# A change to a kernel

A Trainium2 kernel in raw Bass. Each change is traced through the code before it is run; then its result is given, and at the end why.

## The inputs

From the reference program:

~~~python
kernel_name = 'mk_prb_d1_jaxref_r4_e43d69'
_drawn_inputs = setup_inputs
def setup_inputs(seed: int=0):
    np.random.seed(seed)
    _w = jnp.asarray
    def _L0_attn_setup():
        import jax, jax.numpy as jnp
        import numpy as np
        import math
        D_MODEL = 256
        NUM_HEADS = 16
        D_HEAD = D_MODEL // NUM_HEADS
        N_FREQ = D_HEAD // 2 + 1
        COMPRESSION_RATIO = 0.5
        def _spectral_filter(t, mask):
            tf = jnp.fft.rfft(t, axis=-1)
            tf = tf * mask
            return jnp.fft.irfft(tf, n=t.shape[-1], axis=-1).astype(t.dtype)
        key = jax.random.key(seed)
        k_x, k_qkv, k_out, k_b, k_m = jax.random.split(key, 5)
        B, S = (2, 512)
        x = jax.random.normal(k_x, (B, S, D_MODEL), dtype=jnp.float32)
        w_qkv = jax.random.normal(k_qkv, (D_MODEL, 3 * D_MODEL), dtype=jnp.float32) / math.sqrt(D_MODEL)
        w_out = jax.random.normal(k_out, (D_MODEL, D_MODEL), dtype=jnp.float32) / math.sqrt(D_MODEL)
        b_out = jax.random.normal(k_b, (D_MODEL,), dtype=jnp.float32) * 0.01
        init_logit = math.log(COMPRESSION_RATIO / (1.0 - COMPRESSION_RATIO))
        mask_logits = init_logit + 0.1 * jax.random.normal(k_m, (N_FREQ,), dtype=jnp.float32)
        return {'x': x, 'w_qkv': w_qkv, 'w_out': w_out, 'b_out': b_out, 'mask_logits': mask_logits}
    _L0_attn_in = _L0_attn_setup()
    def _L0_ffn_setup():
        import jax, jax.numpy as jnp
        import numpy as np
        import math
        BETA = 0.9
        THRESHOLD = 1.0
        NUM_STEPS = 5
        ALPHA = 2.0
        @jax.custom_vjp
        def spike_fn(u):
            return (u > 0).astype(u.dtype)
        def _spike_fwd(u):
            return (spike_fn(u), u)
        def _spike_bwd(u, g):
            s = jnp.pi / 2.0 * ALPHA * u
            return (g * (ALPHA / 2.0) / (1.0 + s * s),)
        spike_fn.defvjp(_spike_fwd, _spike_bwd)
        key = jax.random.key(seed)
        k1, k2, k3 = jax.random.split(key, 3)
        n_embd = 256
        x = jax.random.normal(k1, (4, 512, n_embd), dtype=jnp.float32)
        W_fc = jax.random.normal(k2, (4 * n_embd, n_embd), dtype=jnp.float32) / math.sqrt(n_embd)
        W_proj = jax.random.normal(k3, (n_embd, 4 * n_embd), dtype=jnp.float32) / math.sqrt(4 * n_embd)
        return {'x': x, 'W_fc': W_fc, 'W_proj': W_proj}
    _L0_ffn_in = _L0_ffn_setup()
    _d = {'L0_attn_x': _L0_attn_in['x'], 'L0_attn_w_qkv': _L0_attn_in['w_qkv'], 'L0_attn_w_out': _L0_attn_in['w_out'], 'L0_attn_b_out': _L0_attn_in['b_out'], 'L0_attn_mask_logits': _L0_attn_in['mask_logits'], 'L0_ffn_W_fc': _L0_ffn_in['W_fc'], 'L0_ffn_W_proj': _L0_ffn_in['W_proj']}
    _x0 = _d['L0_attn_x']
    _d['L0_attn_x'] = jax.random.normal(jax.random.fold_in(jax.random.key(seed), 1), (2, 2048, 256), dtype=_x0.dtype)
    del _x0
    return _d
def setup_inputs(seed=0):
    import zlib
    import numpy as np
    out = dict(_drawn_inputs(seed))
    spreads = {}
    factors = {'L0_attn_b_out': 7.009, 'L0_attn_mask_logits': 35.705}
    for name, (base, spread) in spreads.items():
        noise = np.random.default_rng([zlib.crc32(name.encode()), seed]).standard_normal(out[name].shape)
        drawn = base * np.exp(spread * noise) if base else spread * noise
        out[name] = jnp.asarray(drawn.astype(out[name].dtype))
    for name, factor in factors.items():
        out[name] = (out[name] * factor).astype(out[name].dtype)
    return out
~~~

## The kernel

This version passes the check below. Parts that the changes do not touch are left out, as marked.

~~~python
from contextlib import ExitStack
import numpy as np
import concourse.bass as bass
from concourse import mybir
P = 128
B, S, D = 2, 2048, 256
H, DH = 16, 16
F = 4 * D
NF = DH // 2 + 1
TOK = B * S
KC = D // P
NT = TOK // P
TB = S // P
BLK = 512
NB = TOK // BLK
KT = BLK // P
QB = 2 * H * DH // P
FC = F // P
HALF = S // 2
UNITS = 2 * TB
STEPS = 2 * TB
LEAD = 8
FIRST_MAX = 2 * (UNITS - LEAD)
ALONE = STEPS * (B * H - 1) + LEAD
LAG = 2
PRESETS = 7
WARM = 10
FIRST = 6
PS = 4
QK_BANKS = 2
USES = 3
KEYS = 4 * 16
QUERIES = 4 * 16
SHIFT = 8 * 16
SIDE = 4 * DH
SPIKES = 5
AFTER_COPY = (2, 10, 26)
END_EARLY = [t for t in range(NB) if t % 4 < 3]
END_LATE = [t for t in range(NB) if t % 4 == 3]
END_ORDER = END_EARLY + END_LATE
END_PIECES = (slice(0, 2), slice(2, 3), slice(3, 4))
BETA = 0.9
EPS = 1e-5
SCALE = float(DH) ** -0.5
F32 = mybir.dt.float32
F32R = mybir.dt.float32r
BF16 = mybir.dt.bfloat16
ALU = mybir.AluOpType
ACT = mybir.ActivationFunctionType
AX = mybir.AxisListType.X
def build(nc, x, wqk, wv, wout, bout, logits, wfc, wproj, dft, eye, out):
    with ExitStack() as ctx:
        def sb(name, shape, dt=F32):
            return ctx.enter_context(nc.sbuf_tensor(name, shape, dt))
        def sem(name):
            return ctx.enter_context(nc.semaphore(name))
        qk_dram = nc.dram_tensor("qk_scratch", [2, H, DH, 2, TOK], F32, kind="Internal").ap()
        xnT = sb("xnT", [P, KC, TOK])
        v_all = sb("v_all", [P, NT, D])
        attnT = sb("attnT", [P, KC, TOK])
        counts = sb("counts", [P, NT, D], BF16)
        qst = [sb(f"qst{i}", [P, S], F32R) for i in range(2)]
        kst = [sb(f"kst{i}", [P, S], F32R) for i in range(2)]
        shift_rows = sb("shift_rows", [P, S], F32R)
        ones = sb("ones", [P, P], F32R)
        probs = sb("probs", [P, PS, HALF])
        vst = [sb(f"vst{i}", [P, TB, 32]) for i in range(2)]
        wfc_sb = sb("wfc_sb", [P, KC, F])
        wproj_sb = sb("wproj_sb", [P, FC, D])
        wout_sb = sb("wout_sb", [P, KC, D])
        bout_sb = sb("bout_sb", [P, D])
        ident = sb("ident", [P, P])
        relu_sb = sb("relu_sb", [P, FC, P])
        hid_sb = sb("hid_sb", [P, FC, P])
        y_sb = sb("y_sb", [P, D])
        lif = sb("lif", [P, 7, D])
        o_sb = sb("o_sb", [P, 2, TB // 2, 32])
        o_scaled = sb("o_scaled", [P, TB // 2, 32])
        o_turned = [sb(f"o_turned{i}", [P, D]) for i in range(2)]
        pmax = sb("pmax", [P, TB, 4])
        half_sb = sb("half_sb", [P, BLK])
        nmax = sb("nmax", [P, 8])
        shift = sb("shift", [P, 32])
        shiftT = sb("shiftT", [P, 32])
        rden = sb("rden", [P, TB // 2])
        stats = sb("stats", [P, KT, 6])
        meanvar = sb("meanvar", [P, KT, 2])
        rstd = sb("rstd", [P, 5, KT])
        carrier = sb("carrier", [P, 2])
        filt = sb("filt", [P, 4])
        x_in = attnT[:, 0, 0:2 * KT * D].rearrange("p (b k d) -> p b k d", b=2, k=KT)
        x_norm = attnT[:, 0, 2 * KT * D:4 * KT * D].rearrange("p (b k d) -> p b k d", b=2, k=KT)
        xb = probs[:, 0:2, :].rearrange("p b (c t) -> p b c t", c=KC)
        hilo = [[t.rearrange("p (c t) -> p c t", c=2) for t in
                 (probs[:, 2, :], probs[:, 3, :], relu_sb[:, :, :].rearrange("p f t -> p (f t)"),
                  hid_sb[:, :, :].rearrange("p f t -> p (f t)"))],
                [attnT[:, 1, w * HALF:(w + 1) * HALF].rearrange("p (c t) -> p c t", c=2) for w in range(QB)]]
        early = counts[:, :, :].bitcast(F32).rearrange("p a b -> p (a b)")
        dft_sb, gated_sb, filter_sb = (early[:, k * P:(k + 1) * P] for k in range(3))
# ... lines 100 to 108 left out
        ring = ctx.enter_context(nc.psum_tensor("ring", [P, 3, HALF], F32))
        banks = ctx.enter_context(nc.psum_tensor("banks", [P, 2, BLK], F32))
        po, misc = banks[:, 0, :], banks[:, 1, :]
        even_slot, max_slot, odd_slot = (ring[:, k, :] for k in range(3))
        def first_part(n):
            if n < 2 * TB:
                return n % TB // 2, n // TB * 2 + n % 2
            return TB // 2 + (n - 2 * TB) // 2, n % 2
        def late_copy(g):
            return FIRST < g < ALONE and g % STEPS in AFTER_COPY
        places = {}
        for g in range(0, STEPS * B * H, 2):
# ... lines 121 to 129 left out
        def copies_until(g):
            return sum(late_copy(k) for k in range(0, g + 1, 2))
        def score_slot(g):
            return ring[:, places[g - g % 2][1 + g % 2], :]
        def unit_slot(g):
            return ring[:, places[g - g % 2][0], :]
        def unit_of(s):
            turn, at = divmod((s - LEAD) % UNITS, TB)
            return turn * TB // 2 + at % (TB // 2), at // (TB // 2)
        mx = max_slot.rearrange("p (c e) -> p c e", c=2)
        proj_end = [ring[:, k, :].rearrange("p (k d) -> p k d", k=KT) for k in range(3)]
# ... lines 141 to 174 left out
        half_taken = sem("half_taken")
        half_max = sem("half_max")
# ... lines 177 to 180 left out
        max_step = sem("max_step")
# ... lines 182 to 209 left out
        def use(i, k):
            return USES * i + 2 + k
        DOWN, UP_A, UP_B = range(USES)
        def end_place(t, k):
            return proj_end[(t + (t == NB - 1 and k == KT - 1)) % 3]
        def qk_psum(t, w):
            return mx[:, w - QK_BANKS, :] if t < 5 and w >= QK_BANKS else banks[:, w % QK_BANKS, :]
        block = ctx.enter_context(nc.Block())
        @block.sync
        def _(sp):
# ... lines 220 to 225 left out
            def store_block(t):
                for w in range(QB):
                    g = w % 2
                    sp.wait_ge(lo_done, QB * t + w + 1 + QK_BANKS)
                    for part in range(2):
                        dst = qk_dram[w // 2, g * 8:(g + 1) * 8, :, part, t * BLK:(t + 1) * BLK].rearrange("h d t -> (h d) t")
                        sp.dma_start(dst, hilo[t % 2][w][:, part, :]).then_inc(stored[w][t % 2], 16)
            def load_keys(h, b, piece):
                cols, tok = (slice(at + piece * HALF, at + (piece + 1) * HALF) for at in (0, b * S))
                keys = qk_dram[1, h, :, :, tok].rearrange("d r t -> (d r) t")
                for group in range(4):
                    sp.dma_start(kst[b][group * 2 * DH:(group + 1) * 2 * DH, cols].bitcast(F32),
                                 keys).then_inc(keys_in[b][piece], 16)
            def load_queries(h, b, piece):
                cols, tok = (slice(at + piece * HALF, at + (piece + 1) * HALF) for at in (0, b * S))
                for side in range(2):
                    for part in range(2):
                        r = side * SIDE + part * 2 * DH
                        queries = qk_dram[0, h, :, part:part + 1, tok].broadcast_to([DH, 2, HALF])
                        sp.dma_start(qst[b][r:r + 2 * DH, cols].bitcast(F32), queries).then_inc(queries_in[b][piece], 16)
            def store_shift(n, half):
                sp.wait_ge(shift_turned, n + 1)
                cols = slice(half * HALF, (half + 1) * HALF)
                for side in range(2):
                    dst = shift_rows[side * SIDE:side * SIDE + 2, cols].rearrange("r (t j q) -> r t j q", j=4, q=32)
                    for j in range(4):
                        sp.dma_start(dst[:, :, j, :].bitcast(F32), shiftT[32 * j:32 * j + 16, :]).then_inc(shift_in, 16)
            def move_output(i, half):
                n, h, b = 2 * i + half, i // 2, i % 2
                sp.wait_ge(out_turned, n + 1)
                row, col = h * DH % P, b * S + half * HALF
                dst = attnT[row:row + DH, h * DH // P, col:col + HALF].rearrange("e (t j q) -> e t j q", j=4, q=32)
                for j in range(4):
                    src = o_turned[half][32 * j:32 * j + DH, :].rearrange("e (t q) -> e t q", q=32)
                    sp.dma_start(dst[:, :, j, :], src).then_inc(out_moved[b][half], 16)
            def wait_stored(times):
                for w in range(QB):
                    for k in range(2):
                        sp.wait_ge(stored[w][k], 32 * times)
# ... lines 265 to 280 left out
            def head(h, b, last=False):
                i = 2 * h + b
                if i and not last:
                    sp.wait_ge(exp_done, STEPS * i + 2)
                    load_keys(h + b, 1 - b, 1)
                store_shift(2 * i + 1, 1)
                if i:
                    move_output(i - 1, 1)
                if i and not last:
                    load_queries(h + b, 1 - b, 1)
                if h < H - 1:
                    sp.wait_ge(exp_done, STEPS * i + TB + 2)
                    load_queries(h + 1, b, 0)
                if last:
                    sp.wait_ge(misc_full, use(i - 1, UP_B) + 1)
                    for t in END_LATE:
                        sp.dma_start(ends[t], x_blocks[t]).then_inc(end_x[t], 16)
                if not last:
                    store_shift(2 * i + 2, 0)
                move_output(i, 0)
                if h < H - 1:
                    sp.wait_ge(exp_done, STEPS * i + TB + TB // 2 + 2)
                    load_keys(h + 1, b, 0)
# ... lines 304 to 320 left out
        def _(pool):
# ... lines 322 to 345 left out
            def stage_v(h, b, after):
                pool.wait_ge(pv_done, after)
                pool.tensor_copy(vst[b][:, :, 0:DH],
                                 v_all[:, b * TB:(b + 1) * TB, bass.ds(h * DH, DH)]).then_inc(vst_ready, 1)
# ... lines 350 to 352 left out
            LIF_LINKS = 4 * (SPIKES - 1) + 2
            def square(tile, part, k):
                c = slice(part * FC // 2, (part + 1) * FC // 2)
                pool.wait_ge(misc_taken, use(tile - 1, k) + 1)
                pool.tensor_tensor(hid_sb[:, c], relu_sb[:, c], relu_sb[:, c], ALU.mult).then_inc(squared, 1)
            square(0, 0, UP_A)
            def head(h, b, last=False):
                i = 2 * h + b
                if not last:
                    stage_v(h + b, 1 - b, STEPS * i + PS)
                square(i, 1, UP_B)
                n = LIF_LINKS * i
                pool.wait_ge(misc_taken, use(i, DOWN) + 1)
                pool.tensor_tensor(acc, zeros, zeros, ALU.add)
                pool.tensor_scalar(spks[0], y_sb[:], 1.0, None, ALU.is_gt)
                pool.tensor_scalar(decayed, y_sb[:], BETA, None, ALU.mult).then_inc(lif_step, 1)
                for step in range(1, SPIKES):
                    pool.wait_ge(lif_step, n + 1)
                    pool.tensor_tensor(upd, decayed, y_sb[:], ALU.add).then_inc(lif_step, 1)
                    pool.wait_ge(lif_step, n + 2)
                    pool.tensor_tensor(mem, upd, spks[(step + 1) % 2], ALU.subtract).then_inc(lif_step, 1)
                    pool.wait_ge(lif_step, n + 3)
                    pool.tensor_tensor(acc, acc, spks[(step + 1) % 2], ALU.add).then_inc(lif_step, 1)
                    pool.tensor_scalar(spks[step % 2], mem, 1.0, None, ALU.is_gt)
                    pool.tensor_scalar(decayed, mem, BETA, None, ALU.mult).then_inc(lif_step, 1)
                    n += 4
                pool.wait_ge(lif_step, n + 1)
                pool.tensor_tensor(acc, acc, spks[(SPIKES - 1) % 2], ALU.add).then_inc(lif_step, 1)
                pool.wait_ge(lif_step, n + 2)
                pool.tensor_tensor(carrier[:, 1:2], zeros[:, 0:1], zeros[:, 0:1], ALU.add)
                pool.tensor_copy(counts[:, bass.ds(i, 1), :].rearrange("p a d -> p (a d)"), acc).then_inc(lif_done, 1)
                if not last:
                    square(i + 1, 0, UP_A)
            for h in range(H - 1):
# ... lines 387 to 391 left out
        def _(act):
# ... lines 393 to 396 left out
            def deviation(t):
                act.wait_ge(var_ready, t + 1)
                act.activation(rstd[:, 1, :], rstd[:, 0, :], ACT.Sqrt).then_inc(std_ready, 1)
            def take_transposed(t, p):
                act.wait_ge(tr_done, t + 1 + 2)
                act.wait_ge(xnt_copied, t + 1)
                act.activation(xb[:, p], even_slot.rearrange("p (c e) -> p c e", c=KC),
                               ACT.Copy).then_inc(xb_ready, 1)
            def load_x(t):
                act.wait_ge(ln_done, t - 1)
                act.dma_start(x_in[:, t % 2], x_blocks[t]).then_inc(x_landed[t % 2], 16)
            def take_high(t, w):
                act.wait_ge(qk_ready, QB * t + w + 1)
                if t > 1:
                    act.wait_ge(stored[w][t % 2], 32 * (t // 2))
                act.activation(hilo[t % 2][w][:, 0, :].bitcast(F32R), qk_psum(t, w), ACT.Copy).then_inc(hi_ready, 1)
            def take_v(t):
                act.wait_ge(v_ready, t + 1)
                act.activation(v_all[:, bass.ds(t * KT, KT), :], odd_slot.rearrange("p (k d) -> p k d", k=KT),
                               ACT.Copy).then_inc(v_taken, 1)
# ... lines 417 to 428 left out
                        load_x(t + 3)
                    if t == 4 and w == 1:
                        deviation(6)
                if t < NB - 1:
                    take_transposed(t + 1, (t + 1) % 2)
                if t < 4:
                    deviation(t + 2)
                if t == 4:
                    deviation(7)
                    act.activation(filt[:, 1:2], filt[:, 0:1], ACT.Exp)
                take_v(t)
            def exponentials(g, s):
                act.wait_ge(score_ready, g + 1)
                act.wait_ge(pv_done, g + 1)
                act.activation(probs[:, s % PS, :], score_slot(g), ACT.Exp, scale=SCALE).then_inc(exp_done, 1)
            def take_half(p):
                act.wait_ge(half_ready, p + 1)
                act.wait_ge(half_max, p)
                act.activation(half_sb[:], unit_slot(2 * p)[:, BLK:2 * BLK], ACT.Copy).then_inc(half_taken, 1)
            def take_up(tile, part, k):
                act.wait_ge(misc_full, use(tile - 1, k) + 1)
                act.wait_ge(squared, 2 * tile + part + 1)
                act.activation(relu_sb[:, part * FC // 2:(part + 1) * FC // 2, :],
                               misc.rearrange("p (f t) -> p f t", f=FC // 2), ACT.Relu).then_inc(misc_taken, 1)
            def head(h, b, last=False):
                i = 2 * h + b
                for s in range(FIRST, STEPS + FIRST):
                    if s % 2 == 0 and (s < LEAD or not last):
                        take_half((STEPS * i + s) // 2)
                    if s == 9:
                        take_up(i, 1, UP_B)
                    if s == 25:
                        act.wait_ge(misc_full, use(i, DOWN) + 1)
                        act.wait_ge(lif_done, i + 1)
                        act.activation(y_sb[:], misc[:, 0:D], ACT.Copy).then_inc(misc_taken, 1)
                    if s == 33 and not last:
                        take_up(i + 1, 0, UP_A)
                    if s < STEPS or not last:
                        exponentials(STEPS * i + s, s)
            act.wait_ge(xnt_copied, NB + 2)
            for s in range(FIRST):
                if s % 2 == 0:
                    take_half(s // 2)
                if s in (2, 3):
                    act.wait_ge(stored[s - 2][0], 32 * (NB // 2))
                if s == 1:
                    for w in (2, 3):
                        act.wait_ge(stored[w][0], 32 * (NB // 2))
                    take_up(0, 0, UP_A)
                exponentials(s, s)
            for h in range(H - 1):
                for b in range(B):
                    head(h, b)
            head(H - 1, 0)
            head(H - 1, 1, last=True)
        @block.tensor
        def _(pe):
            def transpose_block(t, p):
                pe.wait_ge(ln_done, t + 1)
                for c in range(KC):
                    for k in range(KT):
                        mm = pe.transpose(even_slot[:, c * BLK + k * P:c * BLK + (k + 1) * P],
                                          x_norm[:, p, k, c * P:(c + 1) * P], ident[:])
                mm.then_inc(tr_done, 1)
            def make_filter():
                pe.wait_ge(filt_dve, 3)
                pe.matmul(odd_slot[:, 0:P], dft_sb, gated_sb, start=True, stop=True).then_inc(filter_done, 1)
            def fold_filter(w):
                pe.wait_ge(filter_taken, 1)
                pe.wait_ge(wqk_in, 16)
                for c in range(KC):
                    mm = pe.matmul(max_slot[:, c * BLK + w * P:c * BLK + (w + 1) * P],
                                   wqk_raw[:, w, c * P:(c + 1) * P], filter_sb,
                                   start=True, stop=True)
                if w == QB - 1:
                    mm.then_inc(fold_done, 1)
            def first_max(n):
                (tile, chunk), c = first_part(n), n % 2
                pe.wait_ge(mx_taken, n + 1)
                if n < 2:
                    pe.wait_ge(lo_done, QB * 4 + QK_BANKS + n + 1 + QK_BANKS)
                if n in (0, TB):
                    pe.wait_ge(keys_in[0][n // TB], KEYS)
                if n in (0, 2 * TB):
                    pe.wait_ge(queries_in[0][n // (2 * TB)], QUERIES)
                pe.matmul(mx[:, c, :], qst[0][:, tile * P:(tile + 1) * P], kst[0][:, chunk * BLK:(chunk + 1) * BLK],
                          start=True, stop=True).then_inc(mx_ready, 1)
            def project_qk(t, p, n=None):
                pe.wait_ge(xb_ready, t + 1)
                for w in range(QB):
                    pe.wait_ge(lo_done, QB * t + w + 1 if t > 5 or (t == 5 and w >= QK_BANKS) else
                               max(QB * (t - 1) + w + 1, 0) + QK_BANKS)
                    for c in range(KC):
                        mm = pe.matmul(qk_psum(t, w), wqk_sb[:, c, w * P:(w + 1) * P], xb[:, p, c, :],
                                       start=(c == 0), stop=(c == KC - 1))
                        if c == KC - 1:
                            mm.then_inc(qk_ready, 1)
                        if n is not None:
                            first_max(n + 2 * w + c)
            def project_v(t, p, n=None, tiles=range(KT)):
                pe.wait_ge(v_taken, t + 1)
                for k in tiles:
                    for c in range(KC):
                        mm = pe.matmul(odd_slot[:, k * D:(k + 1) * D], xb[:, p, c, k * P:(k + 1) * P], wv_sb[:, c, :],
                                       start=(c == 0), stop=(c == KC - 1))
                        if k == KT - 1 and c == KC - 1:
                            mm.then_inc(v_ready, 1)
                        if n is not None:
                            first_max(n + 2 * k + c)
            def next_transpose(t, p):
                pe.wait_ge(xb_ready, t)
                transpose_block(t, p)
            pe.wait_ge(preset, 1)
            for n in range(WARM):
                pe.matmul(max_slot[:, 0:D], lif[:, 4, 0:P], lif[:, 4, :], start=True, stop=True)
            make_filter()
            for w in range(QB // 2):
                fold_filter(w)
            pe.wait_ge(ident_in, 16)
            transpose_block(0, 0)
            for w in range(QB // 2, QB):
                fold_filter(w)
            pe.wait_ge(wv_in, 16)
            pe.wait_ge(xb_ready, 1)
            project_v(0, 0, tiles=range(KT // 2))
            pe.wait_ge(fold_taken, 1)
            for t in range(NB):
                project_qk(t, t % 2, TB * (t - 5) if t > 4 else None)
                if t < NB - 1:
                    next_transpose(t + 1, (t + 1) % 2)
                project_v(t, t % 2, TB * (t - 5) + 8 if t > 4 else None, range(KT) if t else range(KT // 2, KT))
            def rows_of(side):
                return slice(side * SIDE, (side + 1) * SIDE)
            def maximum(g, s, b, c, side):
                (tile, part), rows = unit_of(s), rows_of(side)
                key = (2 * part + c) * BLK
                return pe.matmul(unit_slot(g)[:, c * BLK:(c + 1) * BLK], qst[b][rows, tile * P:(tile + 1) * P],
                                 kst[b][rows, key:key + BLK], start=True, stop=True)
            def scores(g, s, b, side, c):
                half, kt = s // TB, s % TB
                q = half * HALF + c * BLK
                pe.matmul(score_slot(g)[:, c * BLK:(c + 1) * BLK], kst[b][rows_of(side), kt * P:(kt + 1) * P],
                          qst[b][rows_of(side), q:q + BLK], start=True, stop=False)
            def shifted(g, s, side, c):
                q = s // TB * HALF + c * BLK
                mm = pe.matmul(score_slot(g)[:, c * BLK:(c + 1) * BLK], ones[rows_of(side), :],
                               shift_rows[rows_of(side), q:q + BLK], start=False, stop=True)
                if c == 1:
                    mm.then_inc(score_ready, 1)
            def times_v(g, s, b):
                half, kt = s // TB, s % TB
                quarters = probs[:, s % PS, :].rearrange("p (t j q) -> p j t q", j=4, q=32)
                pe.wait_ge(exp_done, g + 1 + 2)
                for j in range(4):
                    mm = pe.matmul(po[32 * j:32 * (j + 1), half * D:(half + 1) * D], vst[b][:, kt, :],
                                   quarters[:, j], start=(kt == 0), stop=(kt == TB - 1))
                mm.then_inc(pv_done, 1)
            def taken(g):
                return FIRST_MAX + 2 + g + 1
            def score_free(x):
                if x == 0:
                    pe.wait_ge(mx_taken, FIRST_MAX + 2)
                elif x == 1:
                    pe.wait_ge(v_taken, NB + 1)
# ... lines 593 to 604 left out
            def pair(h, b, s, last=False, share=None):
                i = 2 * h + b
                g = STEPS * i + s
                ahead = s < LEAD or not last
                mb = b if s < LEAD else 1 - b
                sb_ = b if s < STEPS else 1 - b
                scored = s < STEPS or not last
                even, odd = s % STEPS, (s + 1) % STEPS
                if ahead:
                    if g:
                        pe.wait_ge(exp_done, g + 1)
                    if s == LEAD:
                        pe.wait_ge(keys_in[mb][0], KEYS * (h + 1 + b))
                        pe.wait_ge(queries_in[mb][0], QUERIES * (h + 1 + b))
                    if s == LEAD + TB // 2:
                        pe.wait_ge(keys_in[mb][1], KEYS * (h + 1 + b))
                    if s == LEAD + TB:
                        pe.wait_ge(queries_in[mb][1], QUERIES * (h + 1 + b))
                    maximum(g, s, mb, 0, 0).then_inc(mx_ready, 1)
# ... lines 624 to 628 left out
                if scored:
# ... lines 630 to 635 left out
                    else:
                        score_free(g)
                if scored and (ahead or not share):
                    scores(g, even, sb_, 0, 0)
                    if late_copy(g):
# ... lines 641 to 674 left out
                for v in (s - LAG, s - LAG + 1):
                    if v >= 0 and (v < STEPS or not last):
                        if v % TB == 0:
                            pe.wait_ge(po_taken, 2 * i + v // TB)
                            pe.wait_ge(vst_ready, i + 1 + v // STEPS)
                        times_v(STEPS * i + v, v % STEPS, b if v < STEPS else 1 - b)
            def up(tile, f, side, c):
                return pe.matmul(misc[:, (f % 4) * P:(f % 4 + 1) * P], wfc_sb[rows_of(side), c, f * P:(f + 1) * P],
                                 xnT[rows_of(side), c, tile * P:(tile + 1) * P],
                                 start=(side == 1 and c == 0), stop=(side == 0 and c == KC - 1))
            def down(f, side):
                return pe.matmul(misc[:, 0:D], hid_sb[rows_of(side), f, :], wproj_sb[rows_of(side), f, :],
                                 start=(f == 0 and side == 1), stop=(f == FC - 1 and side == 0))
            def share_of(i, last):
                def share(s, side, c):
                    opens, ends = (side, c) == (1, 0), (side, c) == (0, 1)
                    if opens and last and s > LEAD:
                        pe.wait_ge(score_ready, STEPS * i + s)
                    elif opens:
                        pe.wait_ge(mx_ready, FIRST_MAX + STEPS * i + s)
                    if (side, c) == (0, 0):
                        pe.wait_ge(upper_share, TB * i + s // 2 + 1)
# ... lines 697 to 721 left out
                    if side == 1 and c == (0 if 10 <= s <= 24 else 1):
                        mm.then_inc(upper_share, 1)
                return share
            def head(h, b, last=False):
                share = share_of(2 * h + b, last)
                for s in range(FIRST, STEPS + FIRST, 2):
                    pair(h, b, s, last, (lambda side, c: share(s, side, c)) if s <= 24 or not last else None)
            def up_whole(tile, f):
                for c in range(KC):
                    mm = pe.matmul(misc[:, (f % 4) * P:(f % 4 + 1) * P], wfc_sb[:, c, f * P:(f + 1) * P],
                                   xnT[:, c, tile * P:(tile + 1) * P], start=(c == 0), stop=(c == KC - 1))
                return mm
            pe.wait_ge(wfc_in, 16)
            pe.wait_ge(xnt_copied, NB + 2)
            pe.wait_ge(lo_done, QB * NB + QK_BANKS)
            for f in range(3):
                up_whole(0, f)
            first_share = share_of(0, False)
            for s in range(0, FIRST, 2):
                pair(0, 0, s, share=lambda side, c: first_share(s, side, c))
            for h in range(H - 1):
                for b in range(B):
                    head(h, b)
            head(H - 1, 0)
            head(H - 1, 1, last=True)
            pe.wait_ge(late_in, 32)
            for t in range(NB):
                pe.wait_ge(out_moved[t * BLK // S][t * BLK % S // HALF], 64 * H)
                if t >= 3:
                    pe.wait_ge(end_sum, t - 2)
                for k in range(KT):
                    tok = t * BLK + k * P
                    if t == NB - 1 and k == KT - 1:
                        pe.wait_ge(end_sum, t - 1)
                    for c in range(KC):
                        mm = pe.matmul(end_place(t, k)[:, k, :], attnT[:, c, tok:tok + P], wout_sb[:, c, :],
                                       start=(c == 0), stop=(c == KC - 1))
                    if t == NB - 1 and k + 1 in [part.stop for part in END_PIECES[:-1]]:
                        mm.then_inc(end_proj, 1)
                mm.then_inc(end_proj, 1)
        @block.vector
        def _(dve):
            LN_LINKS = 7
            def block_stats(t):
                base, p = LN_LINKS * t, t % 2
                if t:
                    dve.wait_ge(x_landed[p], 16 * (t // 2 + p))
                for k in range(KT):
                    if t == 0:
                        dve.wait_ge(first_x[k], 16)
                    last = dve.bn_stats(stats[:, k, :], x_in[:, p, k, :])
                last.then_inc(ln_step, 1)
                dve.wait_ge(ln_step, base + 1)
                dve.memset(carrier[:, 0:1], 0.0)
                for k in range(KT):
                    last = dve.bn_aggr(meanvar[:, k, :], stats[:, k, :])
                last.then_inc(ln_step, 1)
                dve.wait_ge(ln_step, base + 2)
                dve.tensor_scalar(rstd[:, 0, :], meanvar[:, :, 1], EPS, None, ALU.add).then_inc(var_ready, 1)
            def block_rstd(t):
                base = LN_LINKS * t
                dve.wait_ge(std_ready, t + 1)
                dve.reciprocal(rstd[:, 2, :], rstd[:, 1, :]).then_inc(ln_step, 1)
                dve.wait_ge(ln_step, base + 3)
                dve.tensor_tensor(rstd[:, 3, :], rstd[:, 2, :], rstd[:, 2, :], ALU.mult).then_inc(ln_step, 1)
                dve.wait_ge(ln_step, base + 4)
                dve.tensor_tensor(rstd[:, 4, :], rstd[:, 3, :], rstd[:, 0, :], ALU.mult).then_inc(ln_step, 1)
                dve.wait_ge(ln_step, base + 5)
                dve.tensor_scalar(rstd[:, 3, :], rstd[:, 4, :], -0.5, 1.5, ALU.mult, ALU.add).then_inc(ln_step, 1)
                dve.wait_ge(ln_step, base + 6)
                dve.tensor_tensor(rstd[:, 4, :], rstd[:, 3, :], rstd[:, 2, :], ALU.mult).then_inc(ln_step, 1)
            def block_scale(t):
                p = t % 2
                dve.wait_ge(ln_step, LN_LINKS * t + 7)
                dve.wait_ge(tr_done, t + 1)
                for k in range(KT):
                    last = dve.tensor_scalar(x_norm[:, p, k, :], x_in[:, p, k, :], meanvar[:, k, 0:1],
                                             rstd[:, 4, k:k + 1], ALU.subtract, ALU.mult)
                last.then_inc(ln_done, 1)
            def normalise(t):
                block_stats(t)
                block_rstd(t)
                block_scale(t)
            def gate_filter():
                dve.wait_ge(filt_act, 1)
                dve.tensor_scalar(filt[:, 2:3], filt[:, 1:2], 1.0, None, ALU.add).then_inc(filt_dve, 1)
                dve.wait_ge(filt_dve, 1)
                dve.reciprocal(filt[:, 3:4], filt[:, 2:3]).then_inc(filt_dve, 1)
                dve.wait_ge(filt_dve, 2)
                dve.wait_ge(dft_in, 16)
                dve.tensor_scalar(gated_sb, dft_sb, filt[:, 3:4], None, ALU.mult).then_inc(filt_dve, 1)
            def first_max(n):
                tile, chunk = first_part(n)
                dve.wait_ge(mx_ready, n + 1)
                dve.tensor_reduce(pmax[:, tile, chunk:chunk + 1], mx[:, n % 2, :], AX, ALU.max).then_inc(mx_taken, 1)
            def even_max(g, s):
                tile, part = unit_of(s)
                dve.wait_ge(mx_ready, FIRST_MAX + g + 1)
                dve.tensor_reduce(pmax[:, tile, 2 * part:2 * part + 1], unit_slot(g)[:, 0:BLK], AX,
                                  ALU.max).then_inc(mx_taken, 1)
            def even_half(g, s):
                tile, part = unit_of(s)
                dve.wait_ge(half_taken, g // 2 + 1)
                dve.tensor_reduce(pmax[:, tile, 2 * part + 1:2 * part + 2], half_sb[:], AX, ALU.max).then_inc(half_max, 1)
            def odd_max(g, s):
                tile, part = unit_of(s)
                if late_copy(g + 1):
                    dve.wait_ge(odd_ready, copies_until(g + 1))
                    dve.tensor_reduce(pmax[:, tile, 2 * part:2 * part + 1], unit_slot(g)[:, 0:BLK], AX,
                                      ALU.max).then_inc(odd_taken, 1)
                    dve.wait_ge(mx_ready, FIRST_MAX + g + 1)
                    dve.tensor_reduce(pmax[:, tile, 2 * part + 1:2 * part + 2], unit_slot(g)[:, BLK:2 * BLK], AX,
                                      ALU.max).then_inc(mx_taken, 1)
                    return
                dve.wait_ge(mx_ready, FIRST_MAX + g + 1)
                dve.tensor_reduce(pmax[:, tile, 2 * part:2 * part + 2],
                                  unit_slot(g).rearrange("p (c e) -> p c e", c=2), AX, ALU.max).then_inc(mx_taken, 1)
            def halve(n, part, chunks):
                dve.wait_ge(mx_taken, chunks + 2)
                dve.tensor_scalar(part, part, 0.5, None, ALU.mult).then_inc(halved, 1)
            def low_part(t, w):
                dve.wait_ge(hi_ready, QB * t + w + 1)
                dve.tensor_tensor(hilo[t % 2][w][:, 1, :].bitcast(F32R), qk_psum(t, w), hilo[t % 2][w][:, 0, :],
                                  ALU.subtract).then_inc(lo_done, 1)
            def split_shift(link, n, half, chunks=None):
                if link == 0:
                    dve.wait_ge(mx_taken, chunks + 2)
                    if n < 2:
                        dve.wait_ge(halved, n + 1)
                    if n:
                        dve.wait_ge(half_max, (chunks - FIRST_MAX) // 2)
                    dve.tensor_reduce(nmax[:], pmax[:, half * 8:half * 8 + 8, :], AX, ALU.max,
                                      negate=True).then_inc(max_step, 1)
                if link == 1:
                    dve.wait_ge(max_step, 2 * n + 1)
                    dve.tensor_copy(shift[:, 0:8].bitcast(F32R), nmax[:]).then_inc(max_step, 1)
                if link == 2:
                    dve.wait_ge(max_step, 2 * n + 2)
                    dve.tensor_tensor(shift[:, 8:16].bitcast(F32R), nmax[:], shift[:, 0:8],
                                      ALU.subtract).then_inc(shift_split, 1)
                if link == 3:
                    dve.wait_ge(shift_split, n + 1)
                    if n:
                        dve.wait_ge(shift_in, SHIFT * n)
                    else:
                        dve.wait_ge(shift_blank, 1)
                    dve.transpose(shiftT[:], shift[:]).then_inc(shift_turned, 1)
            dve.memset(o_scaled[:, :, DH:32], 0.0).then_inc(o_blank, 1)
            dve.memset(shift[:, 16:32], 0.0).then_inc(shift_blank, 1)
            block_stats(0)
            gate_filter()
            block_rstd(0)
            block_scale(0)
            normalise(1)
            for t in range(NB):
                if t == NB - 1:
                    halve(0, pmax[:, 0:8, :], 2 * TB)
                    for link in range(4):
                        split_shift(link, 0, 0, 2 * TB)
                for w in range(QB):
                    if t > 4:
                        for n in range(2):
                            first_max(TB * (t - 5) + 2 * w + n)
                    low_part(t, w)
                    if t == 4 and w < 3:
                        (block_stats, block_rstd, block_scale)[w](6)
                if t < 4:
                    normalise(t + 2)
                if t == 4:
                    normalise(7)
                if t > 4:
                    for n in range(8):
                        first_max(TB * (t - 5) + 8 + n)
            def take_output(h, b, half):
                n = 2 * (2 * h + b) + half
                dve.wait_ge(pv_done, (n + 1) * TB + PS)
                dve.transpose(o_sb[:, half, :, :].rearrange("p t e -> p (t e)"),
                              po[:, half * D:(half + 1) * D]).then_inc(po_taken, 1)
            def weigh_output(n):
                dve.wait_ge(po_taken, n + 1)
                dve.reciprocal(rden[:], o_sb[:, n % 2, :, DH]).then_inc(den_ready, 1)
            def scale_output(n):
                dve.wait_ge(den_ready, n + 1)
                dve.tensor_tensor(o_scaled[:, :, 0:DH], o_sb[:, n % 2, :, 0:DH],
                                  rden[:, :].rearrange("p (t a) -> p t a", a=1).broadcast_to([P, TB // 2, DH]),
                                  ALU.mult).then_inc(normalised, 1)
            def turn_output(n):
                dve.wait_ge(normalised, n + 1)
                if n >= 2:
                    past = n // 2 - 1
                    dve.wait_ge(out_moved[past % 2][n % 2], 64 * (past // 2 + 1))
                else:
                    dve.wait_ge(o_blank, 1)
                dve.transpose(o_turned[n % 2][:], o_scaled[:, :, :].rearrange("p t e -> p (t e)")).then_inc(out_turned, 1)
            def end_bias_of(t):
                dve.wait_ge(end_x[t], 16)
                dve.tensor_tensor(ends[t], ends[t], bout_sb[:, :].rearrange("p (k d) -> p k d", k=1).broadcast_to([P, KT, D]),
                                  ALU.add).then_inc(end_bias, 1)
            def end_base_of(t):
                dve.wait_ge(end_bias, END_ORDER.index(t) + 1)
                dve.wait_ge(lif_done, min(4 * t + 5, NT + 1))
                dve.scalar_tensor_tensor(out=ends[t], in0=counts[:, t * KT:(t + 1) * KT, :], scalar=1.0 / SPIKES,
                                         in1=ends[t], op0=ALU.mult, op1=ALU.add).then_inc(end_base, 1)
            halve(1, pmax[:, TB // 2:TB, 0:2], FIRST_MAX)
            for s in range(0, FIRST, 2):
                even_max(s, s)
                even_half(s, s)
                odd_max(s + 1, s + 1)
            def beside_maxima(h, b, s, last):
                i = 2 * h + b
                g = STEPS * i + s
                if s == FIRST and i:
                    scale_output(2 * i - 1)
                if s == LEAD + 2:
                    for link in range(4):
                        split_shift(link, 2 * i + 1, 1, FIRST_MAX + g - 2)
                if s == LEAD + 4 and i:
                    turn_output(2 * i - 1)
                if s == TB + LAG:
                    take_output(h, b, 0)
                if s == TB + LAG + 2:
                    weigh_output(2 * i)
                if s == TB + LAG + 4:
                    scale_output(2 * i)
                if s == LEAD + TB + 2 and not last:
                    for link in range(4):
                        split_shift(link, 2 * i + 2, 0, FIRST_MAX + g - 2)
                if s == LEAD + TB + 4:
                    turn_output(2 * i)
                if s == STEPS + LAG:
                    take_output(h, b, 1)
                if s == STEPS + LAG + 2:
                    weigh_output(2 * i + 1)
            def head(h, b, last=False):
                for s in range(FIRST, STEPS + FIRST, 2):
                    g = STEPS * (2 * h + b) + s
                    if s < LEAD or not last:
                        even_max(g, s)
                    beside_maxima(h, b, s, last)
                    if s < LEAD or not last:
                        even_half(g, s)
                        odd_max(g + 1, s + 1)
                    if last and s == LEAD + 2:
                        dve.wait_ge(late_in, 32)
                        for t in END_EARLY:
                            end_bias_of(t)
                    if last and s == LEAD + TB:
                        for t in END_LATE:
                            end_bias_of(t)
                    if last and LEAD + TB < s <= LEAD + TB + 12:
                        end_base_of((s - LEAD - TB) // 2 - 1)
            for h in range(H - 1):
                for b in range(B):
                    head(h, b)
            head(H - 1, 0)
            head(H - 1, 1, last=True)
            scale_output(2 * B * H - 1)
            turn_output(2 * B * H - 1)
            for t in range(NB):
                if t in (0, NB - 3):
                    end_base_of(NB - 2 + (t > 0))
                dve.wait_ge(end_base, t + 1)
                for part in ((slice(0, KT),) if t < NB - 1 else END_PIECES):
                    dve.wait_ge(end_proj, t + 1 + (END_PIECES.index(part) if t == NB - 1 else 0))
                    dve.tensor_tensor(ends[t][:, part, :], end_place(t, part.start)[:, part, :], ends[t][:, part, :],
                                      ALU.add).then_inc(end_sum, 1)
FREQS = list(range(NF)) + list(range(1, DH // 2))
def real_dft():
    e = np.arange(DH)
    rows = np.zeros((DH, DH))
    for r, f in enumerate(FREQS):
        weight = (1.0 if f in (0, DH // 2) else 2.0) / DH
        wave = np.cos if r < NF else np.sin
        rows[r] = np.sqrt(weight) * wave(2 * np.pi * f * e / DH)
    full = np.zeros((P, P), np.float32)
    for g in range(P // DH):
        full[g * DH:(g + 1) * DH, g * DH:(g + 1) * DH] = rows
    return full
def kernel(L0_attn_x, L0_attn_w_qkv, L0_attn_w_out, L0_attn_b_out, L0_attn_mask_logits, L0_ffn_W_fc, L0_ffn_W_proj):
    import concourse.bacc as bacc
    from concourse.bass_utils import run_bass_kernel_spmd
    w_qkv = np.asarray(L0_attn_w_qkv)
    wqk = w_qkv[:, 0:2 * D].T.reshape(QB, P, D).transpose(1, 0, 2)
    arrays = {
        "x": np.asarray(L0_attn_x),
        "wqk": wqk,
        "wv": w_qkv[:, 2 * D:3 * D],
        "wout": np.asarray(L0_attn_w_out),
        "bout": np.asarray(L0_attn_b_out),
        "logits": np.asarray(L0_attn_mask_logits)[FREQS * (P // DH)].reshape(P, 1),
        "wfc": np.asarray(L0_ffn_W_fc).T,
        "wproj": np.asarray(L0_ffn_W_proj).T,
        "dft": real_dft(),
        "eye": np.eye(P, dtype=np.float32),
    }
    arrays = {name: np.ascontiguousarray(a) for name, a in arrays.items()}
    nc = bacc.Bacc("TRN2", target_bir_lowering=False, num_devices=1, dynamic_dma_scratch_size=2048)
    args = {
        name: nc.dram_tensor(name, a.shape, mybir.dt.from_np(a.dtype), kind="ExternalInput").ap()
        for name, a in arrays.items()
    }
    out = nc.dram_tensor("out", (B, S, D), F32, kind="ExternalOutput").ap()
    build(nc, out=out, **args)
    r = run_bass_kernel_spmd(nc, [arrays], core_ids=[0])
    return r.results[0]["out"]
~~~

## The check

Each version is built for the chip and then run in the instruction-level simulator with its race detector on. The run must end, and the outputs must be finite and agree with the reference within bounds. A version can fail by a data race, a semaphore race, a deadlock, NaN or inf, wrong values, a read of memory that it has not written, or a refusal by the build. The simulator fills memory that was never written with NaN and refuses most reads of bytes that still belong to an earlier tile.

## Change 1, to the kernel above

~~~diff
--- before.py
+++ after.py
@@ -19,7 +19,7 @@
 HALF = S // 2
 UNITS = 2 * TB
 STEPS = 2 * TB
-LEAD = 8
+LEAD = 10
 FIRST_MAX = 2 * (UNITS - LEAD)
 ALONE = STEPS * (B * H - 1) + LEAD
 LAG = 2
@@ -503,6 +503,8 @@
                 if w == QB - 1:
                     mm.then_inc(fold_done, 1)
             def first_max(n):
+                if n >= FIRST_MAX:
+                    return
                 (tile, chunk), c = first_part(n), n % 2
                 pe.wait_ge(mx_taken, n + 1)
                 if n < 2:
@@ -811,6 +813,8 @@
                 dve.wait_ge(dft_in, 16)
                 dve.tensor_scalar(gated_sb, dft_sb, filt[:, 3:4], None, ALU.mult).then_inc(filt_dve, 1)
             def first_max(n):
+                if n >= FIRST_MAX:
+                    return
                 tile, chunk = first_part(n)
                 dve.wait_ge(mx_ready, n + 1)
                 dve.tensor_reduce(pmax[:, tile, chunk:chunk + 1], mx[:, n % 2, :], AX, ALU.max).then_inc(mx_taken, 1)
@@ -922,7 +926,7 @@
                 dve.wait_ge(lif_done, min(4 * t + 5, NT + 1))
                 dve.scalar_tensor_tensor(out=ends[t], in0=counts[:, t * KT:(t + 1) * KT, :], scalar=1.0 / SPIKES,
                                          in1=ends[t], op0=ALU.mult, op1=ALU.add).then_inc(end_base, 1)
-            halve(1, pmax[:, TB // 2:TB, 0:2], FIRST_MAX)
+            halve(1, pmax[:, TB // 2:FIRST_MAX // 2 - TB // 2, 0:2], FIRST_MAX)
             for s in range(0, FIRST, 2):
                 even_max(s, s)
                 even_half(s, s)
@@ -932,9 +936,9 @@
                 g = STEPS * i + s
                 if s == FIRST and i:
                     scale_output(2 * i - 1)
-                if s == LEAD + 2:
+                if s == LEAD:
                     for link in range(4):
-                        split_shift(link, 2 * i + 1, 1, FIRST_MAX + g - 2)
+                        split_shift(link, 2 * i + 1, 1, FIRST_MAX + g)
                 if s == LEAD + 4 and i:
                     turn_output(2 * i - 1)
                 if s == TB + LAG:
@@ -943,9 +947,9 @@
                     weigh_output(2 * i)
                 if s == TB + LAG + 4:
                     scale_output(2 * i)
-                if s == LEAD + TB + 2 and not last:
+                if s == LEAD + TB and not last:
                     for link in range(4):
-                        split_shift(link, 2 * i + 2, 0, FIRST_MAX + g - 2)
+                        split_shift(link, 2 * i + 2, 0, FIRST_MAX + g)
                 if s == LEAD + TB + 4:
                     turn_output(2 * i)
                 if s == STEPS + LAG:
@@ -965,11 +969,11 @@
                         dve.wait_ge(late_in, 32)
                         for t in END_EARLY:
                             end_bias_of(t)
-                    if last and s == LEAD + TB:
+                    if last and s == TB + 8:
                         for t in END_LATE:
                             end_bias_of(t)
-                    if last and LEAD + TB < s <= LEAD + TB + 12:
-                        end_base_of((s - LEAD - TB) // 2 - 1)
+                    if last and TB + 8 < s <= TB + 20:
+                        end_base_of((s - TB - 8) // 2 - 1)
             for h in range(H - 1):
                 for b in range(B):
                     head(h, b)
~~~

### Trace

1. The hunks in order.
 - `LEAD` 8 → 10, so `FIRST_MAX` 48 → 44 and `ALONE` 1000 → 1002. These feed `unit_of`, `late_copy`, `pair`, `taken` and `share`.
 - PE `first_max` returns for n >= 44 (`mx`, `mx_ready`).
 - DVE `first_max` does the same (`pmax`, `mx_taken`).
 - `halve(1, ...)` covers `pmax[:, 8:14, 0:2]`.
 - The two `split_shift` groups sit at s = LEAD and LEAD+TB, with chunks `FIRST_MAX + g`.
 - `end_bias_of` for END_LATE and `end_base_of` use TB+8 as literals.
 - Among the unedited lines that still read LEAD: `turn_output`, END_EARLY, `take_half`, and the keys and queries waits.

2. Do the units still cover every `pmax` entry once? `first_part`: n = 0..31 gives tiles 0..7, chunks 0..3. n = 32..43 gives tiles 8..13, chunks 0 and 1. `unit_of`: s=0 gives (0-10)%32 = 22, turn 1, at 6: tile 14, part 0. s=1 is tile 15, part 0. s=2 has at 8: tile 8, part 1; s=9 is tile 15, part 1. Tiles 8..15 are then complete. s=10 opens the next head at tile 0, part 0, s=25 ends it at tile 7, part 1, and s=26 is tile 8, part 0. There is no gap and no double entry.

3. Do the skips on PE and DVE match? PE calls at t=7: `project_qk` gives n = 32..39, `project_v` 40..47. DVE calls 32 + 2w + n = 32..39, then 40..47. Both drop 44..47, so `mx_ready` receives 44 increments and `mx_taken` 44 on top of its initial 2 (`pe.wait_ge(mx_taken, n + 1)` lets n = 0 and 1 go straight through two `mx` halves). The return comes before any wait, and the special waits sit at n = 0, 1, 16 and 32, none of them skipped. `score_free(0)` waits for `FIRST_MAX + 2` = 46, exactly the full count, so `max_slot` is not reused early. Unit 0 expects `mx_ready` 45, the next increment.

4. Is the halving right? `first_max` contracts all 128 rows, both sides, hence the 0.5; `maximum` uses one side. The slice stop is 44//2 - 8 = 14: tiles 8..13, columns 0 and 1, all written in step 2. Tiles 14 and 15 are not included, which matters because units 0 and 1 write them unscaled, after `halve` in DVE order. The wait is 44 + 2 = 46. `halve(0)` keeps 34, meaning n through 31, all of tiles 0..7. No NaN entry is read.

5. Does the moved split see all its maxima? Old position LEAD+2 was s=10 and the new LEAD is s=10; likewise 26. Only the counts differ. First trip, i=0, s=10, g=10: the wait is `mx_taken` >= 44 + 10 + 2 = 56, units 0..9. `even_max(10)` precedes it and makes 57, so the wait is satisfiable from DVE's own stream. `half_max` >= (54-44)//2 = 5: even units 0, 2, 4 in the prologue, then 6 and 8. The half of unit 10 comes after the split and belongs to tile 0, which half 1 does not read. At s=26, g=26: units through 25 and 13 halves, for s = 0..24. `even_max(26)` writes tile 8, outside half 0, and tile 8's previous value was already reduced at s=10.

6. The late copies fall at 2, 10 and 26, so units 9 and 25 take the two-piece path just before a split. Their first piece increments only `odd_taken`. Is it covered? The second reduce on the same engine increments `mx_taken` and is waited for. The PSUM page of the Trainium skill states VectorE's queue is strict FIFO, and the count includes that second reduce, issued after the first. The read-after-write is thus held by a real semaphore wait.

7. The last head, i=31, g base 992. Maxima run for s = 6 and 8 on DVE (`s < LEAD`), ACT (`take_half` for s < LEAD) and PE (`ahead`). The split at s=10, g=1002 wants `mx_taken` 44+1002+2 = 1048; units 0..1001 plus 46 give 1048. `half_max` wants 501, and pairs up to g=1000 give 501. `late_copy(1002)`: 1002 % 32 = 10 is in the list, but 1002 < ALONE is false, so `odd_max(1001)` takes the plain path. The matching PE line uses the same predicate. `share` at s=10 is not > LEAD, so it waits for `mx_ready` 44+1002, exactly what exists; from s=12 it uses `score_ready`. Nothing here waits for a missing unit.

8. Buffers and loads. Units 8 and 9 of a head now read `qst[b]`, `kst[b]` with mb = b. Could a load overwrite them? They read tiles 14 and 15 (second query half) and key part 1. `load_queries(..., 1)` and `load_keys(..., 1)` refill those only when `exp_done` has passed STEPS*(i+1)+2, after all scores of that head. In the last head the scores still read the same bytes afterwards. The waits for keys and queries move with LEAD to s = 10, 18, 26. `shift_rows` half 1 in the last head has no explicit exp wait, yet `shift_turned` follows unit 1001, whose PE pair waited for `exp_done` >= 1001, past all of head 30.

9. `turn_output` moves to s = 14 and 30. `o_scaled` is written at s = 6 and 22, so the order write, turn, write is kept: 6, 14, 22, 30, next 6. Can SP then lock? SP goes `store_shift(2i+1)` (trip 10), `move_output(i-1, 1)` (trip 14), query half 1, needed by PE only at s=26. Then `store_shift(2i+2)` (trip 26), `move_output(i, 0)` (trip 30), key half 0 needed at s=10 of the next head. Trip 26 needs unit 26, hence queries issued after trip 14. No cycle appears. `pair`'s `shift_in` wait is among the lines left out.

10. End work: END_EARLY at s=12, still between split and turn; END_LATE at s=24 and bases at 26..36 with (s-24)//2-1 = 0..5, as before the change. `places`, `ends` and the rest of `score_free` are unseen; they take LEAD only through the constants, and 10 is even, as pairing requires.

11. Weighing: every printed count agrees with its new producer. The riskiest read is `nmax` over `pmax` right after units 9 and 25, closed by `dve.wait_ge(mx_taken, chunks + 2)` with chunks = FIRST_MAX + g and by the `half_max` wait. What remains is the unseen slot table at the shifted ALONE. The forecast is a pass.

Verdict before the run: it passes the check (chance of passing: 85 in 100).

### Result

The version passed the check. It also gave the right result on a Trainium2 chip.

## Why change 1 passed

A near version failed with a data race:

~~~text
RaceCondition: Single-core race (core 0)
READ(pmax) without proper synchronization with prior op WRITE(pmax) which is DVE instruction #253, but this READ is only synchronized with DVE instructions through #252.
Prior Instruction I-26084 : DVE TensorReduce wait:S[half_taken]>=5 out=[dt.float32@pmax_set+59:[[64, 128], [1, 1]]] in=[dt.float32@half_sb_set:[[512, 128], [1, 512]]] op=AluOpType.max axis=AxisListType.X  update:S[half_max]++1
Current Instruction I-26094 : DVE TensorReduce wait:S[half_max]>=4 out=[dt.float32@nmax_set:[[8, 128], [1, 8]]] in=[dt.float32@pmax_set+32:[[64, 128], [4, 8], [1, 4]]] op=AluOpType.max axis=AxisListType.X negate=True  update:S[max_step]++1
~~~

From that version to this one:

~~~diff
--- before.py
+++ after.py
@@ -939,5 +939,5 @@
                 if s == LEAD:
                     for link in range(4):
-                        split_shift(link, 2 * i + 1, 1, FIRST_MAX + g - 2)
+                        split_shift(link, 2 * i + 1, 1, FIRST_MAX + g)
                 if s == LEAD + 4 and i:
                     turn_output(2 * i - 1)
@@ -950,5 +950,5 @@
                 if s == LEAD + TB and not last:
                     for link in range(4):
-                        split_shift(link, 2 * i + 2, 0, FIRST_MAX + g - 2)
+                        split_shift(link, 2 * i + 2, 0, FIRST_MAX + g)
                 if s == LEAD + TB + 4:
                     turn_output(2 * i)
~~~

The weak place is the split. With `LEAD = 10`, the maxima of a head's second query half end at unit 9. `split_shift` runs at s = 10, directly after `even_max(10)`, so the reduces of units 8 and 9 are its close neighbours on VectorE. The VectorE page says the pipeline's drain does not make a same-engine read after write safe, and names a semaphore among what does; the race detector passed this read only with one.

At g = 10, `FIRST_MAX + g` is 54. `dve.wait_ge(mx_taken, chunks + 2)` then asks for 56, which is units 0 to 9. `(chunks - FIRST_MAX) // 2` asks `half_max` for 5, the halves of units 0, 2, 4, 6 and 8.

The near version kept `FIRST_MAX + g - 2`, so it asked for 54 and 4. Its message shows the read with `S[half_max]>=4`, and the unordered write with `half_taken`>=5 at `pmax_set+59`. That is 14 * 4 + 3, tile 14, written by `even_half` for unit 8 inside the read range that starts at +32.

In the kernel before the change `LEAD` was 8. The split at s = 10 followed two whole units of the next half, 8 and 9, so `g - 2` covered all eight needed units.

At s = 26 the same edit asks for 13 halves, where the old count would ask for 12 and miss unit 24 (the near version had that count too, but its message does not show that race).

The trace in hindsight. The forecast was right. Step 5 decided it: 56 on `mx_taken` and 5 on `half_max` at g = 10, and 13 halves at g = 26. The near version's message confirms that count from the other side, since it waited for 4. Step 7's last-head figures, 1048 and 501, also recount correctly.



Step 9 left `pair`'s `shift_in` wait, and step 10 `places` and the rest of `score_free`, to lines left out. The pass in the simulator settles these doubts for the checker, and the chip run gave the right result.

To carry over. When a change moves a reduction closer to the writes it reads, recount each semaphore threshold from the last write it needs, even on the same VectorE queue. An offset such as `g - 2` encodes the old distance.
